# A change to a kernel

A Trainium2 kernel in raw Bass. Each change is traced through the code before it is run; then its result is given, and at the end why.

## The inputs

From the reference program:

~~~python
kernel_name = 'mk_adaln_d1_jaxref_r4_df1b01'
~~~

The reference program's inputs, by name, type and shape:

~~~text
L0_attn_x: float32 [4, 2048, 512]
L0_attn_Wqkv: float32 [1536, 512]
L0_attn_bqkv: float32 [1536]
L0_attn_Wo: float32 [512, 512]
L0_attn_bo: float32 [512]
L0_ffn_gate_weight: float32 [128, 512]
L0_ffn_gate_up_proj: float32 [48, 384, 512]
L0_ffn_down_proj: float32 [48, 512, 192]
L0_ffn_old_to_new: int32 [128]
L0_c: float32 [4, 512]
L0_wmod: float32 [512, 3072]
~~~

## The kernel

This version passes the check below. Parts that the changes do not touch are left out, as marked.

~~~python
from contextlib import ExitStack
import numpy as np
import concourse.bass as bass
from concourse import mybir
F32 = mybir.dt.float32
F32R = mybir.dt.float32r
BF16 = mybir.dt.bfloat16
I32 = mybir.dt.int32
ALU = mybir.AluOpType
ACT = mybir.ActivationFunctionType
AX = mybir.AxisListType
P = 128
NB, T, C, H, HD = 4, 2048, 512, 16, 32
KT = C // P
CH = 512
NCH = T // CH
TPC = CH // P
NT = T // P
GH = P // HD
NG = H // GH
# ... lines 21 to 32 left out
BIG = 16384.0
SA, CA1, GA, SB, CB1, GB = range(6)
K_ID, K_NEG = 0, 128
K_I48, K_B16, K_P1, K_BD, K_DUM, K_T4, K_MH = 640, 704, 720, 721, 729, 745, 749
KEPT = 753
K_U, K_ONE, K_MT = KEPT, KEPT + 128, KEPT + 256
NK = 1265
ONE = 1
def constants():
    k = np.zeros((P, NK), np.float32)
    p = np.arange(P)
    k[:, K_ID:K_ID + P] = np.eye(P)
    k[:, K_NEG + 384:K_NEG + 512] = np.where(p[None, :] > p[:, None], NEG, 0.0)
    k[:, K_U:K_U + P] = p[:, None] < p[None, :]
    k[:, K_ONE:K_ONE + P] = 1.0
    k[:, K_I48:K_I48 + NEW] = np.arange(NEW)
    k[:, K_B16:K_B16 + 16] = np.arange(16)
    k[:, K_P1] = p + 1
    k[:, K_BD:K_BD + 8] = p[:, None] % 8 == np.arange(8)[None, :]
    k[:, K_DUM:K_DUM + 16] = NTOK + 1 + (16 * (p[:, None] // 8) + np.arange(16)[None, :]) % CAP
    k[:, K_T4:K_T4 + TPC] = np.arange(TPC)
    k[:, K_MT:K_MT + P] = NEG
    k[:, K_MT + P:K_MT + 2 * P] = np.where(p[:, None] > p[None, :], NEG, 0.0)
    k[:, K_MH:K_MH + TPC] = -0.5
    return k
def rope_tables():
    d = np.arange(HD // 2, dtype=np.float32)
    theta = np.power(np.float32(10000.0), (-np.power(np.float32(2.0), d) / np.float32(HD)).astype(np.float32)).astype(np.float32)
    pos = np.arange(1, T + 1, dtype=np.float32)
    ang = (theta[:, None] * pos[None, :]).astype(np.float32)
    cos = np.cos(ang).astype(np.float32)
    sin = np.sin(ang).astype(np.float32)
# ... lines 65 to 80 stand in the diff
def extent(j, k):
    r = max(k - TPC * j, 0)
    first = 0 if (j, k) == (0, 1) else r * P
    return first, (r + 1) * P - first if k >= TPC * j else 0
def tile_at(j, k):
# ... lines 86 to 92 stand in the diff
ROUND_OF = {tile_at(j, k): r for r, (j, ks) in enumerate(ROUNDS) for k in ks}
def front():
    def tiles(j):
        return [("max", 0, i) for i in range(NTILE) if TILES[i][0] // TPC == j]
    def parts(j, ct):
        return [("turn", j, ct), ("upper", j, ct), ("lower", j, ct)]
    spread = [[] for _ in range(NCK)]
    spread[3] = tiles(0)
    spread[6], spread[7] = tiles(1)[:4], tiles(1)[4:]
    spread[8] = [("most", 0, 0)]
    spread[9] = [("row", 0, 0), ("negated", 0, 0)]
    for i, step in enumerate(tiles(2)):
        spread[10 + i // 3].append(step)
    spread[14], spread[15] = tiles(3)[:4], tiles(3)[4:8]
    for j in range(NCH - 1):
        spread[NG * j].append(("stat", j + 1))
        spread[NG * j + 1].append(("xhat", j + 1))
        for ct in range(KT):
            spread[NG * j + 2] += parts(j + 1, ct)
    out = [("stat", 0), ("xhat", 0)]
    for ct in range(KT):
        out += parts(0, ct)
    for n in range(NCK):
        j, g = divmod(n, NG)
        maxima = [step for step in spread[n] if step[0] == "max"]
        out += [("proj", n, 0)] + maxima[0:1]
        if n:
            out += [("sum", n - 1), ("high", n - 1), ("split", n - 1)]
        out += [("proj", n, 1), ("shuffle", n), ("mul", n, 0), ("mul", n, 1)] + maxima[1:2]
        out += [("vproj", j, g)] + maxima[2:] + [step for step in spread[n] if step[0] != "max"]
    return out + [("sum", NCK - 1), ("high", NCK - 1), ("split", NCK - 1), ("second",)]
# ... lines 124 to 180 stand in the diff
USES = [step for step in STEPS if step[0] in ("max", "row")]
EMPTIED = {step: n + 1 for n, step in enumerate(step for step in STEPS if step[0] in ("max", "vproj"))}
FIRST = [step for step in STEPS if step[0] in ("turn", "proj", "vproj")]
N_USE, N_ROW, N_DVE, N_FIRST, N_V = len(USES), 2 * H, len(EMPTIED), len(FIRST), NT
N_QT = N_FIRST - N_V
NFB = 5
def taken_by(step):
    return [use for use in FIRST if use[0] != "vproj"].index(step) + 1
def routing():
    out = [("join", NG - 1, NCH - 1)]
    for j in range(NCH):
        more = j + 1 < NCH
        if j and more:
            out += [("out", j + 1, 0), ("out", j + 1, 1)]
        out += [("turn", j, ct) for ct in range(KT)] + [("logit", j)]
        if j:
            out.append(("slot", j - 1))
        else:
            out += [("inverse", NG - 1, NCH - 1, i) for i in range(TPC)] + [("scale", NG - 1, NCH - 1), ("widen", 2)]
        out.append(("gate", j))
        if j and more:
            out += [("out", j + 1, 2), ("out", j + 1, 3)]
        if more:
            out.append(("stat", j + 1))
        if j == 0:
            out.append(("widen", 3))
        out += [("back", j, t) for t in range(TPC)] + [("old", j, 0), ("old", j, 1), ("new", j)]
        if more:
            out.append(("norm", j + 1))
        out.append(("place", j))
    return out + [("slot", NCH - 1)]
TERMS = ((0, 0), (1, 0), (0, 1))
# ... lines 213 to 230 left out
def adaln_block(nc, x, wqkv, bqk, bv, wo, bo, cT, wmod, gwT, o2n_col, o2n_row, wgu, wdn, cos, sin, kst, out):
    with ExitStack() as ctx:
        sems = []
        def sem(name, bumped=True):
            s = ctx.enter_context(nc.semaphore(name))
            if bumped:
                sems.append(s)
# ... lines 238 to 244 left out
        vd = dram("vd", [NB, P, NT, NG * P])
        table = dram("table", [NROW, ROW])
        idxd = dram("idxd", [NEW * 256], I32)
        at = [0]
# ... lines 249 to 272 left out
        V = place("V", [P, 2, NT, P], F32)
        V_END = at[0]
        part = place("part", [P, NT, NCH], F32)
        mx = place("mx", [P, NT], F32)
        mT = place("mT", [NT // 2, 2, P], F32R)
# ... lines 278 to 292 left out
        W_END, at[0] = at[0], W_AT + 4 * KT * 3 * NG * P
# ... lines 294 to 302 left out
        at[0] = W_AT
        Pt = place("Pt", [P, NPT, CH], F32)
        Sm = place("Sm", [P, NSM, CH], F32)
# ... lines 306 to 308 left out
        at[0] = OD_AT
# ... lines 310 to 313 left out
        at[0] = QK_END - 8 * T
        hTl = place("hTl", [P, 2, KT, CH], F32R)
        at[0] = QK_END - 8 * T
        hraw = place("hraw", [P, 2, KT, CH], F32)
        assert at[0] <= QK_END
        at[0] = V_END - 4 * NT * P
        st = [st0, place("st1", [P, 4, CH], F32R)]
        assert at[0] <= V_END
        at[0] = PHASE
# ... lines 323 to 333 left out
        at[0] = FRONT_AT
# ... lines 335 to 340 left out
        at[0] = PHASE
# ... lines 342 to 359 left out
        at[0] = POS_AT
# ... lines 361 to 363 left out
        at[0] = SPARE_AT
# ... lines 365 to 373 left out
        at[0] = PHASE
# ... lines 375 to 443 left out
        s2_ready = sem("s2_ready")
        exp_done = sem("exp_done")
        pv_done = sem("pv_done")
# ... lines 447 to 513 left out
        def wait_apart(eng, sem, value):
            eng.wait_ge(sem, value if sem in (scat, *xg_in) else ONE + value)
            eng.sem_inc(passed, 1)
# ... lines 517 to 522 left out
        def _(sp):
# ... lines 524 to 542 left out
            with sp.Fori(0, NB) as b:
                def load_input(j):
                    sp.dma_start(xin[j % 2][:, :, :], x[b, j].rearrange("(t p) c -> p t c", p=P)).then_inc(x_in[j % 2], 16)
                def load_tables(j):
                    for i, of in enumerate((cos, sin)):
                        sp.dma_start(cs[:, j % 2, i], of[:, j * CH:(j + 1) * CH]).then_inc(cs_in[j % 2], 16)
# ... lines 549 to 558 left out
                def store_parts(n):
                    j, g = divmod(n, NG)
# ... lines 561 to 569 left out
                def load_values(g):
                    if g >= 2:
                        wait_apart(sp, pv_done, NV * b + NR * GH * (g - 1))
                    sp.dma_start(V[:, g % 2], vd[b, :, :, g * P:(g + 1) * P]).then_inc(v_in[g % 2], 16)
                def move(hh, j):
                    nn = NCH * hh + j
                    own, cols = slice(hh % GH * HD, (hh % GH + 1) * HD), slice(j * CH, (j + 1) * CH)
                    if hh % GH == 0:
                        wait_apart(sp, ot_out[j], 16 * ((NG - 1) * b + hh // GH))
                    wait_apart(sp, o_free, NCH * H * b + nn + 1)
# ... lines 580 to 582 left out
                def max_row(hh, half):
                    wait_apart(sp, mt_ready, 2 * (H * b + hh) + half + 1)
                    sp.dma_start(QK[3 * HD:3 * HD + 1, hh % 2, 0, half * (T // 2):(half + 1) * (T // 2)].bitcast(F32),
                                 mT[:, half].bitcast(F32)).then_inc(mrow_in[half], 16)
# ... lines 587 to 590 left out
                    sp.dma_start(rows[:, 1], bo.partition_broadcast(P)).then_inc(rows_in, 16)
                def store_group(g, chunks):
                    for j in chunks:
                        wait_apart(sp, ot_ready[j], NG * b + g + 1)
                        cols = slice(j * CH, (j + 1) * CH)
                        sp.dma_start(otd[b, g, :, cols], ot[:, cols]).then_inc(ot_out[j], 16)
                def load_attention(j):
                    wait_apart(sp, ot_out[j], 16 * (NG - 1) * (b + 1))
                    for g in range(NG - 1):
                        sp.dma_start(otc[:, j % 2, g], otd[b, g, :, j * CH:(j + 1) * CH]).then_inc(y_in[j % 2], 16)
                def load_tokens(j):
                    sp.dma_start(xc[:, j % 2], x[b, j].rearrange("(t p) c -> p t c", p=P)).then_inc(c_in[j % 2], 16)
                def store_tokens(j):
                    ci = NCH * b + j
                    wait_apart(sp, y_used, TPC * (ci + 1))
                    sp.dma_start(out[bass.ds(ci * CH, CH), :].rearrange("(t p) c -> p t c", p=P), x1[:, j % 2]).then_inc(x1_out[j % 2], 16)
                for n in range(NCK):
                    j, g = divmod(n, NG)
                    if g == 1 and j + 2 < NCH:
                        load_input(j + 2)
                    if g == 1 and 0 < j < NCH - 1:
                        wait_apart(sp, rope_mul, 2 * (NCK * b + NG * j))
                        load_tables(j + 1)
                    if n == NG * 2 + 2:
                        max_row(0, 0)
                    if g == 0 and j > 0:
                        store_values(j - 1)
                    store_parts(n)
                store_values(NCH - 1)
                for i in range(2):
                    wait_apart(sp, st_out[i], 16 * (NCK // 2) * (b + 1))
                    wait_apart(sp, v_out[i], 32 * (NCH // 2) * (b + 1))
# ... lines 623 to 635 stand in the diff
                    at = b * T + (hh - 1) * P
                    sp.dma_start(table[bass.ds(at, P), GATE:ROW], modd[b, GB * C:(GB + 1) * C].partition_broadcast(P)).then_inc(gb_out, 16)
                    if h == 1 and hh > 1:
                        store_group(g - 1, range(1, NCH - 1))
                    move(hh - 1, 1)
                    if hh < H:
                        max_row(hh, 0)
                    if h == 1 and hh > 1:
                        store_group(g - 1, range(NCH - 1, NCH))
                    move(hh - 1, 2)
                    if hh == H - 2:
                        for j in range(2):
                            load_attention(j)
                            load_tokens(j)
                    if h == 1 and g + 1 < NG:
                        load_values(g + 1)
                    if h == 0 and g < NG:
                        store_group(g - 1, range(1))
                store_tokens(0)
                load_attention(2)
                load_tokens(2)
                move(H - 1, NCH - 1)
                meet(sp, 2 * b + 2)
                def store_rows(j):
                    ci = NCH * b + j
                    wait_apart(sp, u_act, copied(N_TURNED) * b + copied(TURNED.index(("back", j, TPC - 1)) + 1))
                    sp.dma_start(table[bass.ds(ci * CH, CH), 0:C].rearrange("(t p) c -> p t c", p=P), h2[:, :, :]).then_inc(h2_out, 16)
                    wait_apart(sp, n_sb, ci + 1)
                    sp.dma_start(table[bass.ds(ci * CH, CH), C:GATE].rearrange("(t p) c -> p t c", p=P), gN[:, :, :]).then_inc(g_out, 16)
                store_tokens(1)
                load_attention(3)
                load_tokens(3)
# ... lines 668 to 683 left out
            wait_apart(sp, gb_out, 16 * NB * H)
# ... lines 685 to 704 left out
        def _(pool):
# ... lines 706 to 712 left out
            with pool.Fori(0, NB) as b:
# ... lines 714 to 717 left out
                def widen(j):
# ... lines 719 to 724 left out
                def join(g, j):
                    nn = NCH * (GH * g + GH - 1) + j
                    cols = slice(j * CH, (j + 1) * CH)
                    pool.wait_ge(o_moved[nn % 2], ONE + moved(NCH * H - 2 + nn % 2) * b + moved(nn))
# ... lines 729 to 732 left out
                def scale(g, j):
# ... lines 734 to 740 left out
                for step in STEPS:
# ... lines 742 to 746 left out
                    elif kind == "lower":
                        _, j, ct = step
                        part_of = KT * (NCH * b + j) + ct
                        pool.wait_ge(h_upper, ONE + part_of + 1)
                        nc.gpsimd.tensor_tensor(hTl[:, j % 2, ct], hraw[:, j % 2, ct], hTu[:, j % 2, ct], ALU.subtract).then_inc(h_lower, 1)
                    elif kind == "second":
                        for i in range(2):
                            wait_apart(pool, st_out[i], 16 * (NCK // 2) * (b + 1))
                        wait_apart(pool, valued, N_V * (b + 1))
                        wait_apart(pool, rope_mul, 2 * NCK * (b + 1))
                        nc.gpsimd.memset(QK[3 * HD:3 * HD + 1, 1, 1, :].bitcast(F32), 1.0).then_inc(ones_set, 1)
                        wait_apart(pool, ones_set, 3 * b + 3)
                    elif kind == "mul":
                        _, n, i = step
                        j = n // NG
                        chunk = NCK * b + n
                        table_of = cs[:, j % 2, i:i + 1].broadcast_to([P, 2, CH])
                        if n % NG == 0 and i == 0:
                            pool.wait_ge(cs_in[j % 2], ONE + 32 * (NCH // 2 * b + j // 2 + 1))
                        if i == 0:
                            pool.wait_ge(f_act, ONE + N_QT * b + taken_by(("proj", n, 1)))
                            if n >= 2:
                                pool.wait_ge(q_lo, ONE + chunk - 1)
                            nc.gpsimd.tensor_tensor(t1[:, n % 2], qraw[:, n % 2], table_of, ALU.mult).then_inc(rope_mul, 1)
                        else:
                            pool.wait_ge(q_shuf, ONE + chunk + 1)
                            nc.gpsimd.tensor_tensor(qs[:, :, :], qs[:, :, :], table_of, ALU.mult).then_inc(rope_mul, 1)
                    elif kind == "fold":
                        pool.wait_ge(rows_in, ONE + 64 * (b + 1))
                        nc.gpsimd.tensor_tensor(rows[:, 1], rows[:, 0], rows[:, 1], ALU.mult).then_inc(gabo, 1)
                        for k in range(KT):
                            nc.gpsimd.tensor_tensor(wot[:, k], wot[:, k], rows[:, 0], ALU.mult).then_inc(wo_gated, 1)
                    elif kind == "widen":
                        widen(step[1])
                    elif kind == "plus":
# ... lines 782 to 791 stand in the diff
                            if i == 2:
                                pool.wait_ge(sum_done, ONE + N_SUM * H * b + N_SUM * hh + SUMS[r] - 1)
                            nc.gpsimd.tensor_tensor(total, of[0][:, first:CH] if i == 1 else total, of[i][:, first:CH], ALU.add).then_inc(sum_done, 1)
                    elif kind == "join":
                        join(*step[1:])
                    elif kind == "scale":
                        scale(*step[1:])
                    elif kind == "moments":
                        spread_of(0)
                meet(pool, 2 * b + 2)
                for step in ROUTING:
                    if step[0] == "stat":
                        spread_of(step[1])
                    elif step[0] == "widen":
                        widen(step[1])
                    elif step[0] == "join":
                        join(*step[1:])
                    elif step[0] == "scale":
                        scale(*step[1:])
            meet(pool, 2 * NB + 1)
            def gather(ee, u):
                wait_apart(pool, it_in[u], 16 * (ee + 1))
                k = u % HELD
                for f in range(2):
                    pool.indirect_dma_start(X[:, k, f, :], None, table[:, :],
                                            bass.IndirectOffsetOnAxis(ap=it[:, u, f:f + 1], axis=0)).then_inc(xg_in[k], 16)
            def serve(ee, u, follow):
                e = TURN * ee + u
                for f in range(2):
                    wait_apart(pool, z_ready, 2 * e + f + 1)
                    pool.indirect_dma_start(out[:, :], bass.IndirectOffsetOnAxis(ap=it[:, u, f:f + 1], axis=0),
                                            z[:, u % HELD, f, :], None, compute_op=ALU.add).then_inc(scat, 16)
# ... lines 824 to 832 left out
        def _(act):
            act.wait_ge(consts_in, ONE + 96)
            nc.scalar.activation(ce[:, :, :], csT[:, :, :], ACT.Exp, scale=-1.0).then_inc(silu_e, 1)
# ... lines 836 to 839 left out
            with act.Fori(0, NB) as b:
                meet(act, 2 * b + 1)
                def norm(j):
# ... lines 843 to 845 left out
                    for t in range(TPC):
                        nc.scalar.activation(xn[:, t, :], x1[:, j % 2, t, :], ACT.Identity, bias=nmC[:, t:t + 1], scale=rsC[:, t:t + 1]).then_inc(xn_ready, 1)
                n0 = 0
                for step in STEPS:
                    kind = step[0]
                    if kind == "turn":
                        _, j, ct = step
                        act.wait_ge(turned, ONE + KT * NCH * b + KT * j + ct + 1)
                        if n0 == 0:
                            act.wait_ge(modb_set, ONE + b + 1)
                        nc.scalar.activation(hraw[:, j % 2, ct], FB[n0 % NFB], ACT.Identity,
                                             bias=modb[:, ct:ct + 1], scale=modb[:, KT + ct:KT + ct + 1]).then_inc(f_act, 1)
                        n0 += 1
                    elif kind == "upper":
                        _, j, ct = step
                        act.wait_ge(f_act, ONE + N_QT * b + taken_by(("turn", j, ct)))
                        nc.scalar.activation(hTu[:, j % 2, ct], hraw[:, j % 2, ct], ACT.Copy).then_inc(h_upper, 1)
                    elif kind == "proj":
                        _, n, i = step
                        act.wait_ge(projected, ONE + 2 * NCK * b + 2 * n + i + 1)
                        if n:
                            act.wait_ge(rope_mul, ONE + 2 * (NCK * b + n - 1))
                        nc.scalar.activation(qraw[:, n % 2, i], FB[n0 % NFB], ACT.Identity, bias=bqg[:, n % NG, i:i + 1]).then_inc(f_act, 1)
                        n0 += 1
                    elif kind == "vproj":
                        n0 += 1
                    elif kind == "high":
                        n = step[1]
                        j, g = divmod(n, NG)
                        act.wait_ge(rope_add, ONE + NCK * b + n + 1)
                        act.wait_ge(st_out[n % 2], ONE + 16 * (NCK // 2 * b + n // 2))
                        if g == 2:
                            act.wait_ge(qk_in[0][j], ONE + 48 * (H // 2 * b + 1))
                        nc.scalar.activation(st[n % 2][:, 0::2], t1[:, n % 2], ACT.Copy).then_inc(q_hi, 1)
                    elif kind == "copy":
                        _, hh, j = step
                        nn = NCH * hh + j
                        act.wait_ge(pv_done, ONE + NV * b + NR * hh + LAST_ROUND[j] + 1)
                        if nn >= 2:
                            act.wait_ge(o_moved[nn % 2], ONE + moved(NCH * H - 2 + nn % 2) * b + moved(nn - 2))
                        if nn == 0:
# ... lines 887 to 900 stand in the diff
                meet(act, 2 * b + 2)
                n = 0
                for step in ROUTING:
                    kind, j = step[:2]
                    ci = NCH * b + j
                    if kind == "norm":
                        norm(j)
                    elif kind == "turn":
                        ct = step[2]
                        if ct == 0:
                            act.wait_ge(l_ps, ONE + ci)
                        wait_apart(act, u_ready, N_TURNED * b + n + 1)
                        nc.scalar.activation(h2T[:, ct, :], PS[:, 2 + n % 2], ACT.Identity, bias=modb[:, 2 * KT + ct:2 * KT + ct + 1],
                                             scale=modb[:, 3 * KT + ct:3 * KT + ct + 1]).then_inc(u_act, 1)
                        n += 1
                    elif kind == "back":
                        t = step[2]
                        act.wait_ge(u_ready, ONE + N_TURNED * b + n + 1)
                        if t == 0:
                            act.wait_ge(h2_out, ONE + 16 * ci)
                        nc.scalar.activation(h2[:, t, :], PS[:, 2 + n % 2], ACT.Copy).then_inc(u_act, 1)
                        n += 1
                    elif kind == "old":
                        act.wait_ge(u_ready, ONE + N_TURNED * b + n + 1)
                        if j == 0:
                            act.wait_ge(ot_ready[NCH - 1], ONE + NG * (b + 1))
                        nc.scalar.activation((gT, mTb)[step[2]][:, :, :], PS[:, 2 + n % 2].rearrange("p (c q) -> p c q", c=TPC), ACT.Copy).then_inc(u_act, 1)
                        n += 1
                    elif kind == "place":
                        n += 1
                    elif kind == "gate":
                        act.wait_ge(key_ready, ONE + ci + 1)
# ... lines 933 to 939 left out
            def exp_gate(ee, u):
# ... lines 941 to 943 left out
                nc.scalar.activation(e1[:, u % 2], gate_up_banks(u)[0], ACT.Exp, scale=-1.0).then_inc(e_ready, 1)
# ... lines 945 to 954 left out
        def _(pe):
# ... lines 956 to 966 left out
            with pe.Fori(0, NB) as b:
# ... lines 968 to 981 left out
                for step in STEPS:
# ... lines 983 to 1001 left out
                    if kind == "turn":
                        _, j, ct = step
                        pe.wait_ge(xhat_ready, ONE + TPC * (NCH * b + j + 1))
                        for t in range(TPC):
                            last = nc.tensor.transpose(bank[:, t * P:(t + 1) * P], xin[j % 2][:, t, ct * P:(ct + 1) * P], ident)
                        last.then_inc(turned, 1)
                    elif kind == "proj":
                        _, n, i = step
                        j, g = divmod(n, NG)
                        if n == 0 and i == 0:
                            pe.wait_ge(w_lower, ONE + 1)
                            pe.wait_ge(w_in, ONE + 16 * b + 128)
                        if g == 0 and i == 0:
                            pe.wait_ge(h_lower, ONE + KT * (NCH * b + j + 1))
                        for k in range(KT):
                            for w, h in TERMS:
                                last = mm(bank, W[:, w, k, i, g * P:(g + 1) * P], (hTu, hTl)[h][:, j % 2, k],
                                          start=(k, w, h) == (0, *TERMS[0]), stop=(k, w, h) == (KT - 1, *TERMS[-1]))
                        last.then_inc(projected, 1)
                    elif kind == "vproj":
                        _, j, t = step
                        for k in range(KT):
                            for w, h in TERMS:
                                last = mm(bank, (hTu, hTl)[h][:, j % 2, k, t * P:(t + 1) * P], W[:, w, k, 2],
                                          start=(k, w, h) == (0, *TERMS[0]), stop=(k, w, h) == (KT - 1, *TERMS[-1]))
                        last.then_inc(valued, 1)
                    elif kind == "max":
                        _, hh, i = step
                        qb, c, w = TILES[i]
                        if qb % TPC == 0 and c == 0:
                            pe.wait_ge(qk_in[hh % 2][qb // TPC], ONE + 48 * (H // 2 * b + hh // 2 + 1))
                        mm(s1[:, 0:w], QK[0:3 * HD, hh % 2, 0, qb * P:(qb + 1) * P], QK[0:3 * HD, hh % 2, 1, c * CH:c * CH + w],
                           start=True, stop=True).then_inc(s1_ready, 1)
                    elif kind == "row":
                        _, hh, half = step
# ... lines 1037 to 1045 stand in the diff
                            if hh == 0:
# ... lines 1047 to 1054 stand in the diff
                            last = mm(S2[t % NS2][:, first:CH], QK[0:3 * HD + 1, hh % 2, 1, k * P:(k + 1) * P],
                                      QK[0:3 * HD + 1, hh % 2, 0, j * CH + first:(j + 1) * CH], start=True, stop=masked == 0)
                            if masked:
                                last = mm(S2[t % NS2][:, first:first + masked], idbf[:, :], mtbf[:, 2 * P - masked:2 * P], start=False, stop=True)
                            last.then_inc(s2_ready, 1)
                    elif kind == "value":
                        _, hh, r = step
                        j, ks = ROUNDS[r]
                        g, h, at, nn = hh // GH, hh % GH, NR * hh + r, NCH * hh + j
                        pe.wait_ge(sum_done, ONE + N_SUM * H * b + N_SUM * hh + SUMS[r])
                        if hh == 0:
                            c = ks[-1] // TPC
                            pe.wait_ge(v_out[c % 2], ONE + 32 * (NCH // 2 * b + c // 2 + 1))
                        if h == 0 and g > 0 and r == 0:
                            pe.wait_ge(v_in[g % 2], ONE + 16 * ((2 * b + g // 2 + 1) if g % 2 else b + 1))
# ... lines 1070 to 1076 stand in the diff
                               start=begins, stop=r == LAST_USE[j, i])
                        if firsts[1] > firsts[0]:
                            mm(O[j % 2][3 * HD:P, firsts[0]:firsts[1]], onesv[:, :], of[0][:, firsts[0]:firsts[1]], start=begins, stop=False)
                        mm(O[j % 2][3 * HD:P, firsts[1]:CH], onesv[:, :], Sm[:, at % NSM, firsts[1]:CH], start=begins, stop=r == LAST_ROUND[j]).then_inc(pv_done, 1)
                    elif kind == "out":
                        rows_out(*step[1:])
                meet(pe, 2 * b + 2)
                n = 0
                for step in ROUTING:
                    kind, j = step[:2]
                    ci = NCH * b + j
                    if kind in ("turn", "back", "old", "place"):
                        if n >= 2:
                            if TURNED[n - 2][0] == "place":
                                pe.wait_ge(u_dve, ONE + NCH * b + n - 1 - copied(n - 1))
                            else:
                                pe.wait_ge(u_act, ONE + copied(N_TURNED) * b + copied(n - 1))
                        bank = PS[:, 2 + n % 2]
                        n += 1
                    if kind == "out":
                        rows_out(j, step[2])
                    elif kind == "turn":
                        ct = step[2]
                        pe.wait_ge(xn_ready, ONE + TPC * (ci + 1))
                        for t in range(TPC):
                            last = nc.tensor.transpose(bank[:, t * P:(t + 1) * P], xn[:, t, ct * P:(ct + 1) * P], ident)
                        last.then_inc(u_ready, 1)
                    elif kind == "logit":
                        pe.wait_ge(u_act, ONE + copied(N_TURNED) * b + copied(TURNED.index(("turn", j, KT - 1)) + 1))
                        pe.wait_ge(n_sb, ONE + ci)
                        for t in range(TPC):
                            for ct in range(KT):
                                last = mm(PS[:, 4, t * NOLD:(t + 1) * NOLD], h2T[:, ct, t * P:(t + 1) * P], gwt[:, ct, :], start=ct == 0, stop=ct == KT - 1)
# ... lines 1110 to 1189 left out
        def _(dve):
# ... lines 1191 to 1202 left out
            v.tensor_copy(mtbf[:, :], kset[:, K_MT - KEPT:K_MT - KEPT + 2 * P])
            v.tensor_copy(tcol[:, :], K[:, K_T4:K_T4 + TPC])
            v.tensor_copy(sixteen[:, :, :], K[:, K_B16:K_B16 + 16].unsqueeze(2).broadcast_to([P, 16, 8]))
            pre.link(v.tensor_copy(ocf[:, :], oc[:, :]))
            pre.link(v.tensor_scalar(Mold[:, :], K[:, K_I48:K_I48 + NEW], ocf[:, :], None, ALU.is_equal))
            v.tensor_copy(Mbf[:, :], Mold[:, :])
            pre.link(v.tensor_copy(negb[:, :], orow[:, :]))
            pre.link(v.tensor_scalar(negb[:, :], negb[:, :], -1.0, NEG, ALU.is_equal, ALU.mult))
            for m in range(6):
                dve.wait_ge(mod_ps, ONE + m + 1)
                dst = mods[:, m * C:(m + 1) * C]
                if m in (CA1, CB1):
                    pre.link(v.tensor_scalar(dst, PS[0:NB, m], 1.0, None, ALU.add))
                elif m in (GA, GB):
                    pre.link(v.tensor_scalar(sgn[:, :], PS[0:NB, m], 0.0, 2.0, ALU.is_ge, ALU.mult))
                    pre.link(v.tensor_scalar(sgn[:, :], sgn[:, :], 1.0, None, ALU.subtract))
                    pre.link(v.tensor_tensor(dst, PS[0:NB, m], sgn[:, :], ALU.mult))
                    pre.link(v.tensor_scalar(dst, dst, 0.25, None, ALU.max))
                    if m == GB:
                        v.tensor_tensor(dst, dst, sgn[:, :], ALU.mult).then_inc(mod_done, 1)
                    else:
                        pre.link(v.tensor_tensor(dst, dst, sgn[:, :], ALU.mult))
                else:
                    pre.link(v.tensor_copy(dst, PS[0:NB, m]))
            dve.wait_ge(modT_ps, ONE + 1)
            pre.link(v.tensor_copy(modc[:, :, :].rearrange("p b k -> p k b"), PS[:, 6, 0:4 * KT * NB].rearrange("p (k b) -> p k b", b=NB)))
            pre.end()
            a = Chain(dve, chA, 2)
            ck, cp = Chain(dve, chK, 8), Chain(dve, chP, 8)
            with dve.Fori(0, NB) as b:
                meet(dve, 2 * b + 1)
                v.tensor_copy(modb[:, :], modc[:, b, :]).then_inc(modb_set, 1)
# ... lines 1235 to 1241 stand in the diff
                    dve.wait_ge(y_ps, ONE + TPC * ci + t + 1)
                    v.tensor_tensor(x1[:, j % 2, t, :], PS[:, t % 2], xc[:, j % 2, t, :], ALU.add).then_inc(y_used, 1)
                    wait_apart(dve, y_used, TPC * ci + t + 1)
                    v.bn_stats(stC[:, t, :], x1[:, j % 2, t, :]).then_inc(st_done, 1)
                def moments(j):
                    ci = NCH * b + j
                    wait_apart(dve, st_done, TPC * (ci + 1))
                    for t in range(TPC):
                        last = v.bn_aggr(mvC[:, t, :], stC[:, t, :])
                    last.then_inc(ag_done, 1)
                    dve.wait_ge(ag_done, ONE + ci + 1)
                    dve.wait_ge(xn_ready, ONE + TPC * ci)
                    v.tensor_scalar(rsC[:, :], mvC[:, :, 1], EPS, None, ALU.add).then_inc(varC_ready, 1)
                def shift(j):
                    ci = NCH * b + j
                    dve.wait_ge(rsC_done, ONE + ci + 1)
                    v.scalar_tensor_tensor(nmC[:, :], mvC[:, :, 0], -1.0, rsC[:, :], ALU.mult, ALU.mult).then_inc(nm_ready, 1)
                def inverse(g, j, i):
                    cols = slice(j * CH + i * P, j * CH + (i + 1) * P)
                    nn = NCH * (GH * g + GH - 1) + j
                    dve.wait_ge(o_moved[nn % 2], ONE + moved(NCH * H - 2 + nn % 2) * b + moved(nn))
                    v.reciprocal(den[:, cols], den[:, cols]).then_inc(den_inv, 1)
                swap = list(range(HD // 2, HD)) + list(range(HD // 2))
                n0, n1 = 0, 0
                for step in STEPS:
                    kind = step[0]
                    if kind == "stat":
                        j = step[1]
                        ci = NCH * b + j
                        own = xin[j % 2]
                        a.begin(ci)
                        dve.wait_ge(x_in[j % 2], ONE + 32 * b + 16 * (j // 2) + 16)
# ... lines 1274 to 1289 left out
                    elif kind == "vproj":
                        _, j, t = step
# ... lines 1292 to 1312 left out
                    elif kind == "max":
                        _, hh, i = step
                        qb, cc, w = TILES[i]
# ... lines 1316 to 1319 left out
                        if cc == qb // TPC:
                            v.tensor_tensor_reduce(out=s1[:, 0:w], in0=s1[:, 0:w], in1=K[:, K_NEG + CH - w:K_NEG + CH],
                                                   scale=1.0, scalar=-3e38, op0=ALU.add, op1=ALU.max,
                                                   accum_out=part[:, qb, cc:cc + 1]).then_inc(s1_dve, 1)
                        else:
                            v.reduce_max(part[:, qb, cc:cc + 1], s1[:, 0:w], AX.X).then_inc(s1_dve, 1)
                        n1 += 1
                    elif kind == "most":
                        dve.wait_ge(s1_dve, ONE + N_DVE * b + EMPTIED[USES[n1 - 1]])
                        own = slice(step[2] * (NT // 2), (step[2] + 1) * (NT // 2))
# ... lines 1330 to 1333 left out
                    elif kind == "negated":
                        _, hh, half = step
                        dve.wait_ge(mrow_in[half], ONE + 16 * (H * b + hh))
                        dve.wait_ge(s1_ready, ONE + N_USE * b + row_at + 1)
                        v.tensor_scalar(mT[:, half], S1[row_at % NS1][0:NT // 2, 0:P], -1.0, None, ALU.mult).then_inc(mt_ready, 1)
                    elif kind == "inverse":
                        inverse(*step[1:])
                    elif kind == "out":
                        residual(*step[1:])
                    elif kind == "moments":
                        moments(0)
# ... lines 1345 to 1419 left out
                for step in ROUTING:
# ... lines 1421 to 1423 left out
                    elif kind == "inverse":
                        inverse(*step[1:])
                    elif kind == "stat":
                        moments(j)
# ... lines 1428 to 1482 left out
def laid_out(L0_attn_x, L0_attn_Wqkv, L0_attn_bqkv, L0_attn_Wo, L0_attn_bo, L0_ffn_gate_weight, L0_ffn_gate_up_proj,
# ... lines 1484 to 1507 left out
    return {k: np.ascontiguousarray(v) for k, v in a.items()}
# ... lines 1509 to 1518 left out
~~~

## The check

Each version is built for the chip and then run in the instruction-level simulator with its race detector on. The run must end, and the outputs must be finite and agree with the reference within bounds. A version can fail by a data race, a semaphore race, a deadlock, NaN or inf, wrong values, a read of memory that it has not written, or a refusal by the build. The simulator fills memory that was never written with NaN and refuses most reads of bytes that still belong to an earlier tile.

## Change 1, to the kernel above

~~~diff
--- before.py
+++ after.py
@@ -65,16 +65,13 @@
     return (np.tile(np.concatenate([cos, cos]), (GH, 1)),
             np.tile(np.concatenate([-sin, sin]), (GH, 1)))
 def plan():
-    tiles = [(qb, c, min(CH, (qb + 1) * P - c * CH)) for qb in range(NT) for c in range(qb // TPC + 1)]
-    units = [(j, kb) for j in range(NCH) for kb in range(0, TPC * (j + 1), 2)]
-    return tiles, units
-TILES, UNITS = plan()
-NTILE, NU = len(TILES), len(UNITS)
-ENDS = [max(u for u in range(NU) if UNITS[u][0] == j) for j in range(NCH)]
+    return [(qb, c, min(CH, (qb + 1) * P - c * CH)) for qb in range(NT) for c in range(qb // TPC + 1)]
+TILES = plan()
+NTILE = len(TILES)
 SHAPES = ((2, 2), (3, 2, 3), (3, 3, 3, 3), (3, 3, 3, 3, 2, 2))
 ROUNDS = [(j, tuple(range(sum(shape[:r]), sum(shape[:r + 1])))) for j, shape in enumerate(SHAPES) for r in range(len(shape))]
 NR = len(ROUNDS)
-NPT, NSM, LAG = 12, 3, 3
+NPT, NSM, LAG = 12, 4, 3
 N_JOIN = 2 * NCH - 1
 NS1 = NS2 = 3
 NCK = NCH * NG
@@ -86,7 +83,6 @@
     return 2 * j * (j + 1) + k
 FIRST_ROUND = [min(r for r in range(NR) if ROUNDS[r][0] == j) for j in range(NCH)]
 LAST_ROUND = [max(r for r in range(NR) if ROUNDS[r][0] == j) for j in range(NCH)]
-DUE = [tile_at(j, ks[-1]) // 2 + LAG for j, ks in ROUNDS]
 LAST_USE = {(j, i): r for r, (j, ks) in enumerate(ROUNDS) for i in range(len(ks))}
 N_SUM = sum(len(ks) - 1 for _, ks in ROUNDS)
 SUMS = [sum(len(ks) - 1 for _, ks in ROUNDS[:r + 1]) for r in range(NR)]
@@ -124,57 +120,57 @@
 FIRST_HALF = sum(qb < NT // 2 for qb, _, _ in TILES)
 LAST_CHUNK = sum(qb < NT - TPC for qb, _, _ in TILES) + 8
 TILES_FROM = 2
-OUT_AT = (10, 11, 12, 13, 15, 17, 19, 21)
+FIRST_TILES_FROM = 4
+OUT_AT = (8, 9, 10, 11, 12, 13, 14, 16)
 def stream():
-    closing = [[] for _ in range(NU * H + 16)]
-    beside = [[] for _ in range(NU * H)]
+    closing = [[] for _ in range(NR * H + 12)]
+    beside = [[] for _ in range(NR * H)]
     for i in range(LAST_CHUNK, NTILE):
         beside[(i - LAST_CHUNK) // 4].append(("max", 0, i))
     beside[2].append(("most", 0, 1))
     beside[3] += [("row", 0, 1), ("negated", 0, 1)]
     for hh in range(1, H):
-        at = NU * (hh - 1) + TILES_FROM
+        late = TILES_FROM if hh > 1 else FIRST_TILES_FROM
+        at, span = NR * (hh - 1) + late, NR + 1 - late
         for i in range(NTILE):
-            beside[at + i * NU // NTILE].append(("max", hh, i))
+            beside[at + i * span // NTILE].append(("max", hh, i))
             if i in (FIRST_HALF - 1, NTILE - 1):
-                half, n = int(i >= FIRST_HALF), at + i * NU // NTILE
+                half, n = int(i >= FIRST_HALF), at + i * span // NTILE
                 beside[n + 1].append(("most", hh, half))
                 beside[n + 2].insert(0, ("row", hh, half))
                 closing[n + 2].append(("negated", hh, half))
-    ends = {NU * hh + ENDS[j]: (hh, j) for hh in range(H) for j in range(NCH)}
-    for n, (hh, j) in ends.items():
-        closing[n + LAG].append(("copy", hh, j))
-        if hh == H - 1 and j < NCH - 1:
-            closing[n + LAG + 3] += [("join", NG - 1, j), *(("inverse", NG - 1, j, i) for i in range(TPC))]
-            closing[n + LAG + 4].append(("scale", NG - 1, j))
-        elif hh % GH == GH - 1 and hh < H - 1:
-            closing[n + 7].append(("join", hh // GH, j))
-            for i in range(TPC):
-                closing[n + 7 + i].append(("inverse", hh // GH, j, i))
-            closing[n + 7 + TPC].append(("scale", hh // GH, j))
-    last = NU * (H - 1)
+    for hh in range(H):
+        for j in range(NCH):
+            n = NR * hh + LAST_ROUND[j] + LAG
+            closing[n].append(("copy", hh, j))
+            if hh == H - 1 and j < NCH - 1:
+                closing[n + 2] += [("join", NG - 1, j), *(("inverse", NG - 1, j, i) for i in range(TPC))]
+                closing[n + 3].append(("scale", NG - 1, j))
+            elif hh % GH == GH - 1 and hh < H - 1:
+                closing[n + 3].append(("join", hh // GH, j))
+                for i in range(TPC):
+                    closing[n + 3 + i // 2].append(("inverse", hh // GH, j, i))
+                closing[n + 5].append(("scale", hh // GH, j))
+    last = NR * (H - 1)
     for i, t in enumerate(OUT_AT):
         closing[last + t].append(("out", *divmod(i, TPC)))
-    closing[last + OUT_AT[TPC - 1] + 1].append(("moments",))
-    closing[last + NU].append(("normed",))
-    due = [[] for _ in range(NU * H + 16)]
-    for hh in range(H):
-        for r in range(NR):
-            due[NU * hh + DUE[r]].append(("value", hh, r))
-            beside[min(NU * hh + DUE[r] - LAG, NU * H - 1)].append(("plus", hh, r))
-    closing[NU * (H - 3)].append(("fold",))
-    closing[NU * (H - 2) + 2].append(("widen", 0))
-    closing[NU * (H - 2) + 10].append(("widen", 1))
+        if i == TPC - 1:
+            closing[last + t].append(("moments",))
+    closing[last + NR].append(("normed",))
+    closing[NR * (H - 3)].append(("fold",))
+    closing[NR * (H - 2) + 1].append(("widen", 0))
+    closing[NR * (H - 2) + 7].append(("widen", 1))
     out = []
-    for n in range(NU * H + 16):
-        if n < NU * H:
-            out.append(("score", *divmod(n, NU)))
-        out += due[n]
-        if n < NU * H:
-            out += beside[n]
+    for n in range(NR * H + 12):
+        if n < NR * H:
+            out.append(("score", *divmod(n, NR)))
+        if LAG <= n < NR * H + LAG:
+            out.append(("value", *divmod(n - LAG, NR)))
+        if n < NR * H:
+            out += [("plus", *divmod(n, NR))] + beside[n]
         out += closing[n]
     return out
-NV, NPT_B = NR * H, 2 * NU * H
+NV, NPT_B = NR * H, NTILE * H
 def moved(nn):
     return 16 * sum(3 if m % NCH == 0 else 4 for m in range(nn % 2, nn + 1, 2))
 STEPS = front() + stream()
@@ -623,13 +619,13 @@
                 for hh in range(1, H + 1):
                     g, h = divmod(hh, GH)
                     if hh >= 2:
-                        wait_apart(sp, s2_ready, NPT_B * b + 2 * NU * (hh - 1))
+                        wait_apart(sp, s2_ready, NPT_B * b + NTILE * (hh - 1))
                     if hh < H:
                         for j in range(NCH):
                             stack(hh, j, qkd[b, g, h * HD:(h + 1) * HD, :, j * CH:(j + 1) * CH])
+                    max_row(hh - 1, 1)
                     if hh >= 2:
                         move(hh - 2, NCH - 1)
-                    max_row(hh - 1, 1)
                     move(hh - 1, 0)
                     if h == 0 and g == NG - 1:
                         output_weights()
@@ -782,10 +778,10 @@
                         _, hh, r = step
                         j, ks = ROUNDS[r]
                         at = NR * hh + r
-                        pool.wait_ge(exp_done, ONE + NPT_B * b + 2 * NU * hh + tile_at(j, ks[-1]) + 1)
+                        pool.wait_ge(exp_done, ONE + NPT_B * b + NTILE * hh + tile_at(j, ks[-1]) + 1)
                         if at >= NSM:
                             pool.wait_ge(pv_done, ONE + NV * b + at - NSM + 1)
-                        of = [Pt[:, (2 * NU * hh + tile_at(j, k)) % NPT] for k in ks]
+                        of = [Pt[:, (NTILE * hh + tile_at(j, k)) % NPT] for k in ks]
                         for i in range(1, len(ks)):
                             first, _ = extent(j, ks[i])
                             total = Sm[:, at % NSM, first:CH]
@@ -887,14 +883,14 @@
                             act.wait_ge(q_lo, ONE + NCK * (b + 1))
                         nc.scalar.activation(od[:, nn % 2], O[j % 2], ACT.Copy).then_inc(o_free, 1)
                     elif kind == "score":
-                        _, hh, u = step
-                        j, kb = UNITS[u]
-                        for i in range(2):
-                            t = 2 * (NU * hh + u) + i
-                            first, _ = extent(j, kb + i)
+                        _, hh, r = step
+                        j, ks = ROUNDS[r]
+                        for k in ks:
+                            t = NTILE * hh + tile_at(j, k)
+                            first, _ = extent(j, k)
                             act.wait_ge(s2_ready, ONE + NPT_B * b + t + 1)
                             if t >= NPT:
-                                act.wait_ge(pv_done, ONE + NV * b + NR * ((t - NPT) // (2 * NU)) + ROUND_OF[(t - NPT) % (2 * NU)] + 1)
+                                act.wait_ge(pv_done, ONE + NV * b + NR * ((t - NPT) // (NTILE)) + ROUND_OF[(t - NPT) % (NTILE)] + 1)
                             nc.scalar.activation(Pt[:, t % NPT, first:CH], S2[t % NS2][:, first:CH], ACT.Exp, scale=SCALE).then_inc(exp_done, 1)
                     elif kind == "normed":
                         norm(0)
@@ -1037,9 +1033,9 @@
                         pe.wait_ge(max_all, ONE + 2 * (H * b + hh) + half + 1)
                         nc.tensor.transpose(s1[0:NT // 2, 0:P], mx[:, half * (NT // 2):(half + 1) * (NT // 2)], ident).then_inc(s1_ready, 1)
                     elif kind == "score":
-                        _, hh, u = step
-                        j, kb = UNITS[u]
-                        if kb == 0 and j % 2 == 0:
+                        _, hh, r = step
+                        j, ks = ROUNDS[r]
+                        if r == FIRST_ROUND[j] and j % 2 == 0:
                             pe.wait_ge(mrow_in[j // 2], ONE + 16 * (H * b + hh + 1))
                             if hh == 1:
                                 wait_apart(pe, ones_set, 3 * b + 3)
@@ -1047,8 +1043,8 @@
                                 wait_apart(pe, ones_set, 3 * b + 2)
                                 pe.wait_ge(f_act, ONE + N_QT * (b + 1))
                                 pe.wait_ge(s1_dve, ONE + N_DVE * b + EMPTIED["vproj", NCH - 1, TPC - 1])
-                        for i in range(2):
-                            t, k = 2 * (NU * hh + u) + i, kb + i
+                        for k in ks:
+                            t = NTILE * hh + tile_at(j, k)
                             first, masked = extent(j, k)
                             if t >= NS2:
                                 pe.wait_ge(exp_done, ONE + NPT_B * b + t - NS2 + 1)
@@ -1070,7 +1066,7 @@
                         if r == FIRST_ROUND[j] and nn >= 2:
                             pe.wait_ge(o_free, ONE + NCH * H * b + nn - 1)
                         begins = r == FIRST_ROUND[j]
-                        of = [Pt[:, (2 * NU * hh + tile_at(j, k)) % NPT] for k in ks]
+                        of = [Pt[:, (NTILE * hh + tile_at(j, k)) % NPT] for k in ks]
                         firsts = [extent(j, k)[0] for k in ks]
                         for i, k in enumerate(ks):
                             mm(O[j % 2][i * HD:(i + 1) * HD, firsts[i]:CH], V[:, g % 2, k, h * HD:(h + 1) * HD], of[i][:, firsts[i]:CH],
@@ -1235,7 +1231,7 @@
                 def residual(j, t):
                     ci = NCH * b + j
                     if j == 0 and t == 0:
-                        dve.wait_ge(s2_ready, ONE + NPT_B * b + 2 * NU * (H - 1))
+                        dve.wait_ge(s2_ready, ONE + NPT_B * b + NTILE * (H - 1))
                     if t == 0:
                         dve.wait_ge(xg_ready, ONE + ci + 1)
                         dve.wait_ge(x1_out[j % 2], ONE + 32 * b + 16 * (j // 2))
~~~

### Trace

1. Hunks, in order.
 - `plan()` loses `UNITS`, `NU`, `ENDS`, and `NSM` goes from 3 to 4, so `Sm` gets one more slot.
 - `DUE` goes.
 - `stream()` is rebuilt on rounds (`NR` per head) instead of units. `OUT_AT`, `FIRST_TILES_FROM`, and the places of max, most, row, negated, copy, join, inverse, scale, fold, widen, value and plus change. `NPT_B` becomes `NTILE * H`.
 - Sync queue: the `s2_ready` threshold is renamed, and `max_row(hh - 1, 1)` moves ahead of `move(hh - 2, NCH - 1)`.
 - Pool `plus`, Act `score`, PE `score` and `value`, DVE `residual`: counts use `NTILE`, and score loops walk `ks`.

2. Constants. `TILES` has 4·(1+2+3+4) = 40 entries, so `NTILE` = 40. Units were 2+4+6+8 = 20, so `2 * NU` was 40 too. `SHAPES` sums are 4, 8, 12, 16, and `NR` = 2+3+4+6 = 15. `tile_at` starts at 0, 4, 12, 24. All the renamed thresholds on `s2_ready` and `exp_done` keep their values.

3. Can the `Pt` ring (12 slots) stall the new order? PE runs score n, then value n-3. Its score waits for exp of tile t-3, which on Act waits for `pv_done` of the round of t-15. Rounds n-3 to n hold at most 12 tiles, so t-15 lies in round n-4 or earlier, and that value was issued at step n-1. The ring does not block.

4. `Sm` with 4 slots. Pool waits `pv_done, ... at - NSM + 1` before reusing a slot, and PE reads `Sm[:, at % NSM, ...]` in value. Both use the one constant, so the order holds. The growth is 2048 bytes per partition; the surrounding placements and asserts (lines 306 to 313) are left out, so the space total cannot be formed.

5. Copy and O banks. `copy(hh, j)` closes at step NR·hh + LAST_ROUND[j] + 3, the step in which PE issues that value. Act has finished score n by then, so PE's score n is served first. The next user of the same `O` bank waits `o_free` for nn-1 copies, and that copy is placed at an earlier step. No cycle appears here.

6. Sync order. For head hh, `negated(hh, 1)` now falls at step 15·hh+2 for hh ≥ 2, and PE's score needs `mrow_in[1]` at 15·hh + 5 (`FIRST_ROUND[2]` = 5). `max_row(hh, 1)` is issued after the scores of head hh-1, and before `move(hh - 1, 3)`, whose copy is at 15·hh + 2. Taken on its own, the reordering is satisfiable.

7. Now the density of max tiles against the three S1 banks. The code is `beside[at + i * span // NTILE]`. The old spacing was i·20//40, exactly two tiles per step. For hh = 1 the new one has `late` = 4, `span` = 12; for later heads 2 and 14. That averages 3.3 and 2.9 per step. Does a step carrying a `row` now hold more tiles than S1 can take?

8. Head 1 by hand. `FIRST_HALF` = 4 + 8 = 12, so i = 11 gives 11·12//40 = 3, n = at + 3 = 7. `most` goes to step 8, `row` to the front of `beside[9]`, and `negated` to `closing[9]`. Tiles in `beside[9]` need i·12//40 = 5: i = 17 (204), 18 (216), 19 (228). For i = 16 the value is 192//40 = 4, and for i = 20 it is 6. The emitted order at step 9 is therefore score, value, plus, row(1,0), max 17, max 18, max 19, negated(1,0).

9. Banks. `USES` counts both max and row, and negated reads `S1[row_at % NS1]` after `s1_ready` reaches `row_at + 1`. Say the row has use index u. Then max 17, 18, 19 have u+1, u+2, u+3, and with `NS1` = 3 the last falls on the row's own bank. In the old order the row step held two maxima (u+1, u+2), and u+3 came in the following step, after negated.

10. Who can free that bank? The transposed maxima in it are consumed only by `v.tensor_scalar(mT[:, half], S1[row_at % NS1]...)` with `mt_ready`. On DVE that instruction comes after max 19. The Trainium skill's PSUM page states that VectorE's queue is strict FIFO, so negated cannot overtake it. DVE's max 19 consumes PE's max 19 product from S1, so it must follow PE's write.

11. PE's bank-reuse waits are at lines 983 to 1001, and DVE's wait before max at 1316 to 1319; both are left out. A ring reuse guarded for the row's consumer makes PE's max 19 wait for `mt_ready` from negated(1,0), negated sits behind DVE's max 19, and that sits behind PE's max 19: a closed cycle. Were there no such wait, PE would overwrite the row result before negated reads it, and negated would read max 19's product instead. `EMPTIED` holds only max and vproj, so a reuse of a row's bank has to be tied to the negated step, which fits the first case.

12. Later heads do the same. With span 14, i = 11 gives 3, the row is at offset 5, and i = 15, 16, 17 share it. For half 1, i = 39 gives 13, so the row lands at 15·hh + 2, offset 0 of the next head, with tiles i = 0, 1, 2. Head 0 is clear: `beside[3]` holds row and negated with no max after them, since tiles 32 to 39 end in `beside[1]`.

13. Remaining places, briefly. The join steps are on the step of the copy plus 2 or 3, and `o_moved` comes from the sync queue, which step 6 left free. `residual`'s wait equals its old value. Nothing there outranks the S1 cycle.

14. Weighing. The collision of max 19 with the live row bank at step 9 of the first batch entry follows from the step order on every schedule. With a guarded bank reuse, PE and DVE wait on each other and the rest stops behind them. An overwritten row result is the fallback if the left-out wait does not cover the row. The forecast is a deadlock.

Verdict before the run: it deadlocks (chance of passing: 5 in 100).

### Result

The version deadlocked.

~~~text
DeadlockException: Deadlock detected!
simulate(): machine quiescent with 7 timeline(s) still parked — deadlock:
  Core 0: DVE waits for PE, PE waits for DVE.
  The program has branches, so an instruction said to be still to come may never run.
  Core 0: DVE is stuck at I-22013 (EventSemaphore, just before kernel.py:1321): s1_ready (Sem156) is 63 and must be >= 64. PE I-11363 (Matmult, kernel.py:1029) adds 1 on each pass of its loop, and PE is stuck in that loop at I-12482; 671 more instructions would add to it.
  Core 0: PE is stuck at I-12482 (Matmult, kernel.py:1029): mt_ready (Sem159) is 3 and must be >= 4. DVE I-21630 (TensorScalarPtr, kernel.py:1334) adds 1 on each pass of its loop, and DVE is stuck in that loop at I-22013; 31 more instructions would add to it.
  Core 0: PL is stuck at I-3152 (RegisterAlu, just before kernel.py:790): exp_done (Sem163) is 28 and must be >= 31. ACT I-6618 (Activation, kernel.py:894) adds 1 on each pass of its loop, and ACT is stuck in that loop at I-6767; 639 more instructions would add to it.
  Core 0: SP is stuck at I-700 (EventSemaphore, just before kernel.py:581): mt_ready (Sem159) is 3 and must be >= 4. DVE I-21630 (TensorScalarPtr, kernel.py:1334) adds 1 on each pass of its loop, and DVE is stuck in that loop at I-22013; 31 more instructions would add to it.
  Core 0: ACT is stuck at I-6767 (RegisterAlu, just before kernel.py:894): s2_ready (Sem162) is 28 and must be >= 29. PE I-12169 (Matmult, kernel.py:1054) adds 1 on each pass of its loop, and PE is stuck in that loop at I-12482; 639 more instructions would add to it.
~~~

## Trying a fix

Steps 8 to 11 hold. PE's max 19, use 63, waits for `mt_ready` 4, the third `negated`; DVE waits for `s1_ready` 64, max 19, before it. The denser `span` spacing set this off. `negated` must precede the row's third follower, at every head as step 12 lists.

~~~diff
--- before.py
+++ after.py
@@ -138,6 +138,5 @@
                 half, n = int(i >= FIRST_HALF), at + i * span // NTILE
                 beside[n + 1].append(("most", hh, half))
-                beside[n + 2].insert(0, ("row", hh, half))
-                closing[n + 2].append(("negated", hh, half))
+                beside[n + 2] += [("row", hh, half), ("negated", hh, half)]
     for hh in range(H):
         for j in range(NCH):
~~~

`beside[n + 2]` is still empty when the pair is added, so `row` and `negated` precede every maximum of that step, in both halves of heads 1 to 15. DVE then needs only the row, which PE issues before max 19. No count or space changes. `negated` still waits for `mrow_in`, whose sync transfers belong to earlier steps. The main risk is a fault hidden so far, in the tighter join, scale and out placements with their left-out waits. Chance of passing: 77 in 100.

The patched version passed the check.

The run confirms that moving `negated` next to `row` opens the cycle, and that the join, scale and out placements hid no further fault that the check finds; the patched version was not run on a chip. The patch cures the fault and keeps the change's spacing. It orders a little more than the ring asks for: DVE now negates before it reduces the first two maxima after the row, which the ring would have allowed first.

## Why change 1 failed

The rule comes from the printed step order and from the message, since PE's reuse wait is left out of the print: `negated` frees the row's bank in the three-slot `S1` ring, so at most two uses may stand between `row` and `negated`.

The earlier kernel placed maxima by `i * NU // NTILE`, two tiles per step, so a `negated` in `closing` came early enough.

A chip would hang too: the Trainium skill's PSUM page makes VectorE's queue strict FIFO and has matmuls start and complete in program order. A chip run: not run.

The trace in hindsight. The forecast was right. Steps 8 to 11 hold and decided it.

Step 11 rested on left-out lines for the bank-reuse waits and chose a guarded reuse by inference. The message settles that: PE waits on `mt_ready`, so the alternative overwrite did not arise. The stall on Act agrees with the step named: 27 scored tiles, through round 9 of head 0, make `s2_ready` 28 with `ONE`.

The same crowding in later heads (step 12) was not reached in the failing run; the patched version places `negated` before those maxima as well.

To carry over. When a change packs more tiles per step into a fixed ring of PSUM banks, count the uses issued between a bank's fill and the step that frees it, on every engine's in-order queue, against the number of banks.
